# A change to a kernel

A Trainium2 kernel in Tile. Each change is traced through the code before it is run; then its result is given, and at the end why.

## The inputs

From the reference program:

~~~python
kernel_name = 'mk_conv_preact_d2_conv_nchw512_fcde54'
def setup_inputs(seed: int = 0):
    np.random.seed(seed)
    _w = jnp.asarray
    def _rec_inputs():
        import jax
        import jax.numpy as jnp
        _gk = jax.random.key(seed)
        x = -0.0002928 + 1 * jax.random.normal(jax.random.fold_in(_gk, 1), (8, 512, 32, 32), jnp.float32)
        return x
    x = _rec_inputs()
    def _L0_conv_setup():
        import jax, jax.numpy as jnp
        import numpy as np
        N_GROUPS = 32
        N_HEADS = 8
        GN_EPS = 1e-05
        key = jax.random.key(seed)
        k1, k2, k3 = jax.random.split(key, 3)
        B, C, H, W = (8, 512, 32, 32)
        x = jax.random.normal(k1, (B, C, H, W), dtype=jnp.float32)
        gn_w = jnp.ones((C,), dtype=jnp.float32)
        gn_b = jnp.zeros((C,), dtype=jnp.float32)
        qkv_w = jax.random.normal(k2, (3 * C, C), dtype=jnp.float32) * 0.02
        qkv_b = jnp.zeros((3 * C,), dtype=jnp.float32)
        proj_w = jax.random.normal(k3, (C, C), dtype=jnp.float32) * 0.02
        proj_b = jnp.zeros((C,), dtype=jnp.float32)
        return {'x': x, 'gn_w': gn_w, 'gn_b': gn_b, 'qkv_w': qkv_w, 'qkv_b': qkv_b, 'proj_w': proj_w, 'proj_b': proj_b}
    _L0_conv_all = _L0_conv_setup()
    _L0_conv_in = {k: v for k, v in _L0_conv_all.items() if k in ('gn_w', 'gn_b', 'qkv_w', 'qkv_b', 'proj_w', 'proj_b', )}
    del _L0_conv_all
    def _L1_conv_setup():
        import jax, jax.numpy as jnp
        import numpy as np
        B, C, H, W = (4, 512, 32, 32)
        HEADS = 8
        EPS = 1e-05
        key = jax.random.key(seed)
        ks = jax.random.split(key, 9)
        s = 1.0 / np.sqrt(C)
        return {'x': jax.random.normal(ks[0], (B, C, H, W), dtype=jnp.float32), 'w_q': jax.random.normal(ks[1], (C, C), dtype=jnp.float32) * s, 'w_k': jax.random.normal(ks[2], (C, C), dtype=jnp.float32) * s, 'w_v': jax.random.normal(ks[3], (C, C), dtype=jnp.float32) * s, 'w_head': jax.random.normal(ks[4], (HEADS, HEADS), dtype=jnp.float32) * (1.0 / np.sqrt(HEADS)), 'in_gamma': jnp.ones((HEADS,), dtype=jnp.float32) + 0.1 * jax.random.normal(ks[5], (HEADS,), dtype=jnp.float32), 'in_beta': 0.1 * jax.random.normal(ks[6], (HEADS,), dtype=jnp.float32), 'w_proj': jax.random.normal(ks[7], (C, C), dtype=jnp.float32) * s, 'b_proj': 0.02 * jax.random.normal(ks[8], (C,), dtype=jnp.float32)}
    _L1_conv_all = _L1_conv_setup()
    _L1_conv_in = {k: v for k, v in _L1_conv_all.items() if k in ('w_q', 'w_k', 'w_v', 'w_head', 'in_gamma', 'in_beta', 'w_proj', 'b_proj', )}
    del _L1_conv_all
    return {
        "x": x,
        "L0_conv_gn_w": _L0_conv_in["gn_w"],
        "L0_conv_gn_b": _L0_conv_in["gn_b"],
        "L0_conv_qkv_w": _L0_conv_in["qkv_w"],
        "L0_conv_qkv_b": _L0_conv_in["qkv_b"],
        "L0_conv_proj_w": _L0_conv_in["proj_w"],
        "L0_conv_proj_b": _L0_conv_in["proj_b"],
        "L1_conv_w_q": _L1_conv_in["w_q"],
        "L1_conv_w_k": _L1_conv_in["w_k"],
        "L1_conv_w_v": _L1_conv_in["w_v"],
        "L1_conv_w_head": _L1_conv_in["w_head"],
        "L1_conv_in_gamma": _L1_conv_in["in_gamma"],
        "L1_conv_in_beta": _L1_conv_in["in_beta"],
        "L1_conv_w_proj": _L1_conv_in["w_proj"],
        "L1_conv_b_proj": _L1_conv_in["b_proj"],
    }
~~~

## The kernel

This version passes the check below. Parts that the changes do not touch are left out, as marked.

~~~python
from contextlib import ExitStack
import concourse.bass as bass
import concourse.tile as tile
from concourse import mybir
from concourse.bass import ts
from concourse.masks import make_identity
from concourse._compat import with_exitstack
F32 = mybir.dt.float32
I32 = mybir.dt.int32
AF = mybir.ActivationFunctionType
ALU = mybir.AluOpType
AX = mybir.AxisListType
PSUM = bass.MemoryType.PSUM
DRAM = bass.MemoryType.DRAM
ENG = mybir.EngineType
P = 128
GN_CH = 16
EPS = 1e-5
Z_MAX, RZ_MAX = 1e17, 1e10
class Agenda:
    def __init__(self):
        self.work = {}
    def at(self, slot, fn):
        self.work.setdefault(slot, []).append(fn)
    def run(self, slot):
        for fn in self.work.pop(slot, []):
# ... lines 27 to 34 left out
):
    nc = tc.nc
    B, C, T = x_d.shape
# ... lines 38 to 41 left out
    D = C // H
    NCC = C // P
    NT = T // P
    FB = 512
    NFB = T // FB
    S0 = float(1.0 / (D ** 0.25))
    S1 = float(D ** -0.5)
    const = ctx.enter_context(tc.tile_pool(name="g_const", bufs=1))
# ... lines 50 to 54 left out
    stat = ctx.enter_context(tc.tile_pool(name="g_stat", bufs=2))
# ... lines 56 to 58 left out
    ps_a = ctx.enter_context(tc.tile_pool(name="g_ps_a", bufs=2, space=PSUM))
    def load_x(chunks):
        tiles = []
# ... lines 62 to 71 left out
    gnw = column("gnw", gn_w)
    gnb = column("gnb", gn_b)
    qkvb = column("qkvb", qkv_b)
# ... lines 75 to 86 left out
    for half in range(2):
        rows = slice(half * D, (half + 1) * D)
        nc.vector.tensor_copy(whs[rows], whv[rows, half])
# ... lines 90 to 95 left out
    w0 = weights("w0", qkv_wT)
# ... lines 97 to 103 left out
    ones = const.tile([P, P], F32, tag="ones", name="ones")
    nc.vector.memset(ones, 1.0)
    epst = const.tile([P, 1], F32, tag="epst", name="epst")
    nc.vector.memset(epst, EPS)
# ... lines 108 to 120 left out
    pbq = ps_a.tile([P, FB], F32, tag="acc", name="pbq")
    for oc in range(2 * NCC):
        for c in range(NCC):
            nc.tensor.matmul(
                pbq[:, oc : oc + 1], w0[:, c, ts(oc, P)], gnb[:, c : c + 1],
                start=(c == 0), stop=(c == NCC - 1),
            )
    nc.vector.tensor_add(bqk, pbq[:, : 2 * NCC], qkvb[:, : 2 * NCC])
    nc.vector.tensor_scalar_mul(bqk, bqk, S0)
    pbv = ps_a.tile([P, FB], F32, tag="acc", name="pbv")
    for c in range(NCC):
        gb = stat.tile([P, P], F32, tag="gb", name=f"gb_{c}")
        nc.vector.tensor_scalar_mul(gb, ones, gnb[:, c : c + 1])
        nc.tensor.matmul(
            pbv, gb, w0[:, c, 2 * C : 3 * C], start=(c == 0), stop=(c == NCC - 1)
        )
    nc.vector.tensor_add(bv, pbv, bv)
    def group_stats(x, nm):
# ... lines 139 to 144 left out
        means = stat.tile([P, NCC], F32, tag="means", name=f"means_{nm}")
        nc.vector.tensor_copy(means, mv[:, :, 0])
        pm = ps_a.tile([P, FB], F32, tag="acc", name=f"pm_{nm}")
        nc.tensor.matmul(pm[:, :NCC], gavg, means, start=True, stop=True)
        gm = stat.tile([P, NCC], F32, tag="gm", name=f"gm_{nm}")
        nc.vector.tensor_copy(gm, pm[:, :NCC])
        dm = stat.tile([P, NCC], F32, tag="dm", name=f"dm_{nm}")
        nc.vector.tensor_sub(dm, means, gm)
# ... lines 153 to 155 left out
        pv = ps_a.tile([P, FB], F32, tag="acc", name=f"pv_{nm}")
        nc.tensor.matmul(pv[:, :NCC], gavg, sq, start=True, stop=True)
        var = stat.tile([P, NCC], F32, tag="var", name=f"var_{nm}")
        nc.vector.tensor_copy(var, pv[:, :NCC])
        return gm, dm, var, inv_std(var, f"g_{nm}")
    def inv_std(var, nm):
        sd = stat.tile([P, var.shape[1]], F32, tag="sd", name=f"sd_{nm}")
        nc.scalar.activation(sd, var, AF.Sqrt, bias=epst)
        r = stat.tile([P, var.shape[1]], F32, tag="rstd", name=f"rstd_{nm}", bufs=4)
        nc.vector.reciprocal(r, sd)
        return r
    def normalize(dst, x, mean, scale):
        for c in range(NCC):
            nc.vector.tensor_scalar(
                dst[:, c], x[c], mean[:, c : c + 1], scale[:, c : c + 1],
                ALU.subtract, ALU.mult,
            )
    def project(w, o0, rhs, nm, evacuate):
        for oc in range(NCC):
            for f in range(NFB):
                ps = ps_a.tile([P, FB], F32, tag="acc", name=f"{nm}_{oc}_{f}")
# ... lines 177 to 183 left out
    def project_v(w, o0, n, v, nm, bias):
        for tk in range(NT):
            ps = ps_a.tile([P, FB], F32, tag="acc", name=f"{nm}_{tk}")
# ... lines 187 to 191 left out
            if bias is not None:
                nc.vector.tensor_add(v[:, tk], ps[:, :C], bias)
            elif tk % 2:
                nc.scalar.copy(v[:, tk], ps[:, :C])
            else:
                nc.vector.tensor_copy(v[:, tk], ps[:, :C])
    def attention(nm, groups, scores, weighted, squares=None):
        work = [(gi, h, i, j) for gi, (h, js) in enumerate(groups) for i, j in enumerate(js)]
        waiting = []
        aT = {}
        def back(gi, h, i, j, e):
# ... lines 203 to 205 left out
            for half in range(2):
# ... lines 207 to 210 left out
                dst = aT[gi][:, ts(half, n4), i]
                if half:
                    nc.scalar.copy(dst, pt)
                else:
                    nc.vector.tensor_copy(dst, pt)
            if i == len(js) - 1:
                weighted(gi, h, js, aT.pop(gi))
        for gi, h, i, j in work:
            ps = ps_s.tile([P, T], F32, tag="sc", name=f"sc_{nm}_{h}_{j}")
# ... lines 220 to 223 left out
            z = nmpool.tile([P, 1], F32, tag="z", name=f"z_{nm}_{h}_{j}")
            nc.scalar.activation(e, ps, AF.Exp, bias=mx, accum_out=z)
# ... lines 226 to 228 left out
            if squares is not None:
                nc.vector.tensor_mul(squares[:, H + h, j : j + 1], z, rz)
                junk = epool.tile([P, T], F32, tag="junk", name=f"junk_{nm}_{h}_{j}", bufs=1)
                nc.scalar.activation(
                    junk, e, AF.Square, accum_out=squares[:, h, j : j + 1]
# ... lines 234 to 239 left out
    gm, _, var, r1 = group_stats(x, f"0")
    v2 = stat.tile([P, NCC], F32, tag="v2", name=f"v2")
    nc.vector.tensor_mul(v2, var, r1)
    nc.vector.tensor_mul(v2, v2, r1)
    r2 = inv_std(v2, f"gg")
    sc = stat.tile([P, NCC], F32, tag="sc", name=f"scale")
    nc.vector.tensor_mul(sc, r1, r2)
    nc.vector.tensor_mul(sc, sc, gnw)
    n = act.tile([P, NCC, T], F32, tag="n", name=f"n0")
    normalize(n, x, gm, sc)
# ... lines 250 to 252 left out
    def evac_qk(dst, off):
        def go(oc, f, ps):
            bias = bqk[:, off + oc : off + oc + 1]
            if f % 2:
                nc.scalar.activation(dst[:, oc, ts(f, FB)], ps, AF.Identity, bias=bias, scale=S0)
            else:
                nc.vector.tensor_scalar(dst[:, oc, ts(f, FB)], ps, S0, bias, ALU.mult, ALU.add)
        return go
    project(w0, 0, n, f"pq0", evac_qk(q, 0))
    project(w0, C, n, f"pk0", evac_qk(k, NCC))
    project_v(w0, 2 * C, n, v, f"pv0", bv)
    normalize(n, x, gm, r1)
    def scores0(h, j, ps):
        r = slice((h % 2) * D, (h % 2) * D + D)
# ... lines 267 to 271 left out
    def weighted0(gi, h, js, aT):
        r = slice((h % 2) * D, (h % 2) * D + D)
        w = len(js) * P
        pa = ps_a.tile([P, FB], F32, tag="acc", name=f"pa0_{gi}")
        for c in range(NT):
            nc.tensor.matmul(
                pa[r, :w], v[:, c, ts(h, D)], aT[:, c].rearrange("p i q -> p (i q)"),
                start=(c == 0), stop=(c == NT - 1),
            )
        dst = n[r, h // 2, js[0] * P : js[0] * P + w]
        nc.vector.tensor_add(dst, pa[r, :w], dst)
# ... lines 283 to 286 left out
    def residual(bias):
        def go(oc, f, ps):
            dst = x[oc][:, ts(f, FB)]
            nc.vector.scalar_tensor_tensor(dst, ps, bias[:, oc : oc + 1], dst, ALU.add, ALU.add)
        return go
    project(wp0, 0, n, f"pp0", residual(pb0))
    gm, dm, _, r1 = group_stats(x, f"1")
    y = act.tile([P, NCC, T], F32, tag="n", name=f"y1")
    normalize(y, x, gm, r1)
# ... lines 296 to 299 left out
    def evac_q(oc, f, ps):
        src = ps.rearrange("p (i j) -> p j i", j=NT)
        dst = q[:, oc, :, ts(f, fi)]
        if f % 2:
            nc.scalar.copy(dst, src)
        else:
            nc.vector.tensor_copy(dst, src)
    def evac_k(oc, f, ps):
        if f % 2:
            nc.scalar.copy(k[:, oc, ts(f, FB)], ps)
# ... lines 310 to 315 left out
    nc.vector.tensor_mul(ys, dm, r1)
    nc.vector.tensor_scalar_mul(ys, ys, float(T))
    pvs = ps_a.tile([P, FB], F32, tag="acc", name=f"pvs")
    for h in range(H):
        for half in range(2):
            for c in range(NCC):
                nc.tensor.matmul(
                    pvs[half * D : half * D + D, h : h + 1],
                    wv[:, c, ts(h, D)], ys[:, c : c + 1],
# ... lines 325 to 329 left out
    squares = stat.tile([P, 2 * H, NT], F32, tag="squares", name=f"squares")
    pairs = [(0, 2), (1, 3), (4, 6), (5, 7)]
    qs = {}
    def scores1(g, j, ps):
        js = next(p for p in pairs if j in p)
        i = js.index(j)
        if i == 0:
            t = qspool.tile([P, NCC, 2, P], F32, tag="qs", name=f"qs_{g}_{j}")
            for c in range(NCC):
                nc.gpsimd.tensor_scalar(
                    t[:, c], q[:, c, js[0] : js[1] + 1 : 2], whs[:, g, c : c + 1], S1,
                    ALU.mult, ALU.mult,
# ... lines 342 to 349 left out
    def weighted1(gi, h, js, aT):
        r = slice((js[0] % 2) * D, (js[0] % 2) * D + D)
        pa = ps_a.tile([P, 2, P], F32, tag="acc", name=f"pa1_{gi}", padded_shape=[P, 4, P])
        for c in range(NT):
            nc.tensor.matmul(
                pa[r], v[:, c, ts(h, D)], aT[:, c],
# ... lines 356 to 358 left out
    attention(
        f"l1", [(g, p) for g in range(H) for p in pairs], scores1, weighted1, squares
    )
    red = stat.tile([P, 2 * H], F32, tag="red", name=f"red")
    nc.vector.reduce_sum(red, squares, axis=AX.X)
    pr = ps_a.tile([P, FB], F32, tag="acc", name=f"pr")
    nc.tensor.matmul(pr[:, : 2 * H], ones, red, start=True, stop=True)
# ... lines 366 to 368 left out
    var = stat.tile([P, H], F32, tag="ivar", name=f"ivar")
    nc.vector.tensor_mul(var, mean, mean)
    nc.vector.tensor_sub(var, mom[:, :H], var)
    a = inv_std(var, f"i")
# ... lines 373 to 377 left out
    for h in range(H):
        nc.vector.tensor_scalar(
            o[:, :, h], o[:, :, h], a[:, h : h + 1], cv[:, h : h + 1], ALU.mult, ALU.add
# ... lines 381 to 406 left out
):
    nc = tc.nc
    B, C, T = x_d.shape
    H = w_head.shape[0]
    D = C // H
    NCC = C // P
    NT = T // P
    FB = 512
    NFB = T // FB
    S0 = float(1.0 / (D ** 0.25))
    S1 = float(D ** -0.5)
    NR = 8
    Q8 = D // H
    const = ctx.enter_context(tc.tile_pool(name="const", bufs=1))
# ... lines 421 to 432 left out
    gnw = column("gnw", gn_w)
    gnb = column("gnb", gn_b)
    qkvb = column("qkvb", qkv_b)
# ... lines 436 to 443 left out
    ones = const_tile("ones", [P, P])
    nc.vector.memset(ones, 1.0)
# ... lines 446 to 462 left out
    with tc.tile_pool(name="ps_w", bufs=1, space=PSUM) as ps_w:
# ... lines 464 to 487 left out
    def rsqrt(pool, v, nm, w, steps=3):
        def t(s, dt=F32):
            return pool.tile([P, w], dt, tag=f"rs{s}_{w}", name=f"rs{s}_{nm}")
        sh = t("i", I32)
        nc.vector.tensor_scalar(sh, v.bitcast(I32), 1, None, ALU.arith_shift_right)
        g = t("g", I32)
        nc.vector.tensor_scalar(g, sh, -1.0, float(0x5F3759DF), ALU.mult, ALU.add)
        y = g.bitcast(F32)
        hv = t("h")
        nc.vector.tensor_scalar_mul(hv, v, -0.5)
        for s in range(steps):
            u = t("u")
            nc.vector.tensor_mul(u, y, y)
            nc.vector.tensor_mul(u, u, hv)
            yn = t(f"y{s}")
            nc.vector.scalar_tensor_tensor(yn, u, 1.5, y, ALU.add, ALU.mult)
            y = yn
        return y
    class GroupStats:
        def __init__(self, pool, psum, mv, nm, keep=3):
            self.keep = keep
            self.pool, self.psum, self.mv, self.nm = pool, psum, mv, nm
            self.w = mv.shape[1]
        def tile(self, tag, bufs=None):
            return self.pool.tile([P, self.w], F32, tag=tag, name=f"{tag}_{self.nm}", bufs=bufs)
        def means(self):
            self.m = self.tile("gs_m")
            nc.vector.tensor_copy(self.m, self.mv[:, :, 0])
            self.pm = self.psum(f"pm_{self.nm}")
            nc.tensor.matmul(self.pm[:, :self.w], gavg, self.m, start=True, stop=True)
        def squares(self):
            self.gm = self.tile("gs_gm", self.keep)
            nc.vector.tensor_copy(self.gm, self.pm[:, :self.w])
            self.dm = self.tile("gs_dm", self.keep)
            nc.vector.tensor_sub(self.dm, self.m, self.gm)
            sq = self.tile("gs_sq")
            nc.vector.tensor_mul(sq, self.dm, self.dm)
            nc.vector.tensor_add(sq, sq, self.mv[:, :, 1])
            self.pv = self.psum(f"pv_{self.nm}")
            nc.tensor.matmul(self.pv[:, :self.w], gavg, sq, start=True, stop=True)
        def root(self):
            self.var = self.tile("gs_var")
            nc.vector.tensor_copy(self.var, self.pv[:, :self.w])
            ve = self.tile("gs_ve")
            nc.vector.tensor_scalar_add(ve, self.var, EPS)
            y = rsqrt(self.pool, ve, self.nm, self.w)
            self.r1 = self.tile("gs_r1", self.keep)
            nc.vector.tensor_copy(self.r1, y)
    def channel_stats(pool, x, mv, nm):
        bn = pool.tile([P, NFB, 6], F32, tag="bn", name=f"bn_{nm}")
        for f in range(NFB):
            nc.vector.bn_stats(bn[:, f], x[:, ts(f, FB)])
        nc.vector.bn_aggr(mv, bn.rearrange("p f s -> p (f s)"))
    with ExitStack() as l0:
        xpool = l0.enter_context(tc.tile_pool(name="xpool", bufs=2))
        wpool = l0.enter_context(tc.tile_pool(name="wpool", bufs=1))
        act = l0.enter_context(tc.tile_pool(name="act", bufs=1))
        epool = l0.enter_context(tc.tile_pool(name="epool", bufs=7))
        zpool = l0.enter_context(tc.tile_pool(name="zpool", bufs=2))
        stat = l0.enter_context(tc.tile_pool(name="stat", bufs=2))
        ps_s = l0.enter_context(tc.tile_pool(name="ps_s", bufs=2, space=PSUM))
        ps_a = l0.enter_context(tc.tile_pool(name="ps_a", bufs=1, space=PSUM))
        def small_psum(nm):
            return ps_a.tile([P, FB], F32, tag="small", name=nm)
        def score_psum(nm):
            return ps_s.tile([P, 2, FB], F32, tag="s", name=nm)
        def load_x(b):
            tiles = []
            for c in range(NCC):
                t = xpool.tile([P, T], F32, tag=f"x{c}", name=f"x_{b}_{c}")
                nc.sync.dma_start(out=t, in_=x_d[b, ts(c, P), :])
                tiles.append(t)
            return tiles
        xs = {0: load_x(0)}
        def load_weights(t, src, o0, o1):
            for c in range(NCC):
                nc.scalar.dma_start(out=t[:, c, o0:o1], in_=src[ts(c, P), o0:o1])
        w0 = wpool.tile([P, NCC, 3 * C], F32, tag="w0", name="w0")
        wp0 = wpool.tile([P, NCC, C], F32, tag="wp0", name="wp0")
        for part in (1, 2, 0):
# ... lines 568 to 600 stand in the diff
                    channel_stats(stat, xs[b][c], mv[:, c], f"0_{b}_{c}")
            else:
                sums = stat.tile([P, 2, NCC], F32, tag="xsum", name=f"xsum_{b}")
                neg = stat.tile([P, NCC], F32, tag="xneg", name=f"xneg_{b}")
                def first(c):
                    junk = zpool.tile([P, T], F32, tag="junk", name=f"junk0_{b}_{c}", bufs=1)
                    nc.scalar.activation(
                        junk, xs[b][c], AF.Identity, accum_out=sums[:, 0, c : c + 1]
                    )
                def second(c):
                    junk = zpool.tile([P, T], F32, tag="junk", name=f"junk1_{b}_{c}", bufs=1)
                    nc.scalar.activation(
                        junk, xs[b][c], AF.Square, bias=neg[:, c : c + 1],
                        accum_out=sums[:, 1, c : c + 1],
                    )
                def moments(m):
                    nc.vector.tensor_scalar_mul(mv[:, :, m], sums[:, m], 1.0 / T)
                    if m == 0:
                        nc.vector.tensor_scalar_mul(neg, sums[:, 0], -1.0 / T)
                for c in range(NCC):
                    agenda.at(slot + 2 * c, lambda c=c: first(c))
# ... lines 622 to 659 stand in the diff
                if scale is None:
                    nc.scalar.copy(dst, ps)
                else:
                    nc.scalar.activation(dst, ps, AF.Identity, bias=bias, scale=scale)
            else:
                if scale is None:
                    nc.vector.tensor_copy(dst, ps)
                else:
                    nc.vector.tensor_scalar(dst, ps, scale, bias, ALU.mult, ALU.add)
        def channels(w, o0, rhs, nm, oc):
            ps = score_psum(f"{nm}_{oc}")
            for f in range(NFB):
                for c in range(NCC):
                    nc.tensor.matmul(
                        ps[:, f], w[:, c, o0 + oc * P : o0 + (oc + 1) * P],
                        rhs[:, c, ts(f, FB)],
                        start=(c == 0), stop=(c == NCC - 1),
                    )
            return ps
        def qk0(b, which, oc):
            tiles, o0 = (q_t, 0) if which == "q" else (k_t, NCC)
            if oc == 0:
                tiles[b] = act.tile([P, NCC, T], F32, tag=which, name=f"{which}0_{b}")
            ps = channels(w0, o0 * P, n_t[b], f"p{which}0_{b}", oc)
            evac(
                oc, tiles[b][:, oc], ps.rearrange("p f t -> p (f t)"), S0,
                bq[:, o0 // NCC, oc : oc + 1],
            )
        def v0(b, i):
            if i == 0:
                v_t[b] = act.tile([P, NT, C], F32, tag="v", name=f"v0_{b}")
            ps = score_psum(f"pv0_{b}_{i}")
            for m in range(2):
                for c in range(NCC):
                    nc.tensor.matmul(
                        ps[:, m], n_t[b][:, c, ts(2 * i + m, P)], w0[:, c, 2 * C :],
                        start=(c == 0), stop=(c == NCC - 1),
                    )
            evac(i, v_t[b][:, 2 * i : 2 * i + 2], ps)
        def out0(b, oc):
            ps = channels(wp0, 0, xa_t[b], f"pp0_{b}", oc)
            x = xs[b][oc]
            nc.vector.scalar_tensor_tensor(
                x, ps.rearrange("p f t -> p (f t)"), pb0[:, oc : oc + 1], x, ALU.add, ALU.add
            )
            nc.sync.dma_start(out=x1_d[b][ts(oc, P), :], in_=x)
            channel_stats(stat, x, mvs[:, b, oc], f"o0_{b}_{oc}")
        NG = NT
        NI = NFB * (H // 2) * NG
        def attention0(b, agenda):
            q, k, v = q_t[b], k_t[b], v_t[b]
            e, acc, u, zacc, zc, rzb = {}, {}, {}, {}, {}, {}
            def scores(i):
                f, hp, kc = i // (NG * H // 2), i // NG % (H // 2), i % NG
                ps = score_psum(f"s0_{b}_{i}")
                for c in range(2):
                    for m in range(2):
                        r = slice(m * D, m * D + D)
                        k0 = kc * P + c * D
                        nc.tensor.matmul(
                            ps[c * D : c * D + D, m], k[r, hp, k0 : k0 + D], q[r, hp, ts(f, FB)],
                            start=True, stop=True,
                        )
                e[i] = epool.tile([P, 2, FB], F32, tag="e", name=f"e0_{b}_{i}")
                nc.scalar.activation(e[i], ps, AF.Exp)
            def sums(i):
                g, kc = i // NG, i % NG
                if kc == 1:
                    zacc[g] = zpool.tile([P, 2, FB], F32, tag="zacc", name=f"zacc_{b}_{g}")
                    nc.vector.tensor_add(zacc[g], e[i - 1], e[i])
                elif kc > 1:
                    nc.vector.tensor_add(zacc[g], zacc[g], e[i])
            def values(i):
                g, hp, kc = i // NG, i // NG % (H // 2), i % NG
                if kc == 0:
                    acc[g] = [
                        ps_a.tile([P, FB], F32, tag=f"a{a}", name=f"a0_{b}_{g}_{a}", bufs=2 - a)
                        for a in range(2)
                    ]
                for a in range(2):
                    rows = slice(a * D, a * D + D)
                    for m in range(2):
                        nc.tensor.matmul(
                            acc[g][a][m * D : m * D + D], v[rows, kc, ts(2 * hp + m, D)],
# ... lines 744 to 768 stand in the diff
                nc.vector.reciprocal(rz, zs)
                zd = dram.tile([2, FB], F32, tag=f"zd0_{b}_{g}", name=f"zd0_{b}_{g}")
                nc.sync.dma_start(out=zd, in_=rz)
                rzb[g] = zpool.tile([P, FB], F32, tag="rzb", name=f"rzb_{b}_{g}")
                for m in range(2):
                    nc.sync.dma_start(
                        out=rzb[g][m * D : m * D + D], in_=zd[m].partition_broadcast(D)
                    )
                col = b * H + g
                junk = stat.tile([P, T // P], F32, tag="junk0", name=f"junkz_{b}_{g}")
                nc.vector.tensor_scalar(
                    junk, zs, 1.0, 0.0, ALU.mult, ALU.add, accum_out=chk[:, 1, col : col + 1]
                )
                r2 = stat.tile([P, T // P], F32, tag="r20", name=f"r2_{b}_{g}")
                nc.vector.scalar_tensor_tensor(
                    r2, rz, 1.0 / RZ_MAX, rz, ALU.mult, ALU.mult,
                    accum_out=chk[:, 0, col : col + 1],
# ... lines 786 to 794 stand in the diff
                    scores(i + 1)
                if i >= 2:
                    for w in (i - 2, i - 1):
                        values(w)
                        sums(w)
                    if (i - 1) % NG == NG - 1:
                        g = (i - 1) // NG
                        agenda.at(i + 2, lambda g=g: totals(g))
                        agenda.at(i + 6, lambda g=g: reciprocals(g))
# ... lines 804 to 836 stand in the diff
                for i in range(4):
                    qk0(b + 1, "k", i)
                    ag.run(slot)
                    slot += 1
                for i in range(4):
                    v0(b + 1, i)
            ag.flush()
            for oc in range(NCC):
                out0(b, oc)
            if b + 1 < B:
                for i in range(4):
                    qk0(b + 1, "q", i)
    with ExitStack() as l1:
        ypool = l1.enter_context(tc.tile_pool(name="ypool", bufs=1))
        qopool = l1.enter_context(tc.tile_pool(name="qopool", bufs=1))
        kvpool = l1.enter_context(tc.tile_pool(name="kvpool", bufs=1))
        rawpool = l1.enter_context(tc.tile_pool(name="rawpool", bufs=2))
        wtpool = l1.enter_context(tc.tile_pool(name="wtpool", bufs=1))
        repool = l1.enter_context(tc.tile_pool(name="repool", bufs=2 * NR))
        epool = l1.enter_context(tc.tile_pool(name="epool1", bufs=2))
        e2pool = l1.enter_context(tc.tile_pool(name="e2pool", bufs=3))
        zpool = l1.enter_context(tc.tile_pool(name="zpool1", bufs=1))
        stat = l1.enter_context(tc.tile_pool(name="stat1", bufs=2))
        gstat = l1.enter_context(tc.tile_pool(name="gstat", bufs=1))
        ps_a = l1.enter_context(tc.tile_pool(name="ps1_a", bufs=1, space=PSUM))
        ps_m = l1.enter_context(tc.tile_pool(name="ps1_m", bufs=3, space=PSUM))
        QB = T // NQB
        KB = 2 * P
        NKB = T // KB
        NX = 2 * NQB * NKB
        QLAG = NX // NQB
        R_ORDER = (0, 4, 1, 5, 2, 6, 3, 7)
        MLAG = 4
        def m_psum(nm):
            return ps_m.tile([P, 2, FB], F32, tag="m", name=nm)
        def small_psum1(nm):
            return m_psum(nm)[:, 0]
        y_t, qo_t, k_t, v_t, w_t = {}, {}, {}, {}, {}
        def load_w(key, src, chunks=range(NCC)):
            tag = {"v": "wtB", "p": "wp"}.get(key[0], "wtA")
            for c in chunks:
                if c == 0:
                    w_t[key] = wtpool.tile(
                        [P, NCC, C], F32, tag=tag, name=f"w{key[0]}_{key[1]}"
                    )
                nc.sync.dma_start(out=w_t[key][:, c], in_=src[ts(c, P)])
        def load_y(b, chunks=range(NCC)):
            for c in chunks:
                if c == 0:
                    y_t[b] = ypool.tile([P, NCC, T], F32, tag="y", name=f"y_{b}")
                nc.sync.dma_start(out=y_t[b][:, c], in_=x1_d[b][ts(c, P), :])
        gs = GroupStats(
            gstat, small_psum1, mvs.rearrange("p b c s -> p (b c) s"), "1", keep=1
        )
        gs.means()
        gs.squares()
        gs.root()
        gneg = const_tile("gneg", [P, B * NCC])
        nc.vector.scalar_tensor_tensor(gneg, gs.gm, -1.0, gs.r1, ALU.mult, ALU.mult)
        ys = gstat.tile([P, B, NCC], F32, tag="ys", name="ys")
        nc.vector.scalar_tensor_tensor(
            ys.rearrange("p b c -> p (b c)"), gs.dm, float(T), gs.r1, ALU.mult, ALU.mult
        )
        def normalize1(b, chunks=range(NCC)):
            for c in chunks:
                i = b * NCC + c
                y = y_t[b][:, c]
                if c % 2:
                    nc.scalar.activation(
                        y, y, AF.Identity, bias=gneg[:, i : i + 1], scale=gs.r1[:, i : i + 1]
                    )
                else:
                    nc.vector.tensor_scalar(
                        y, y, gs.gm[:, i : i + 1], gs.r1[:, i : i + 1],
                        ALU.subtract, ALU.mult,
# ... lines 912 to 927 left out
        def k_leave():
            for b, oc, ps in k_half.due:
                nc.scalar.copy(k_t[b][:, oc, :FB], ps[:, 0])
# ... lines 931 to 933 left out
        def v_pair(b, i):
# ... lines 935 to 944 left out
            nc.scalar.copy(v_t[b][:, 2 * i], ps[:, 0])
            nc.vector.tensor_copy(v_t[b][:, 2 * i + 1], ps[:, 1])
        vs = const_tile("vs", [P, H, B])
        def v_sums():
            ps = m_psum("pvs")
            w = w_t["v", 0]
            pv = ps[:, 0, : H * B].rearrange("p (g b) -> p g b", b=B)
            for g in range(H):
                for c in range(NCC):
                    for two in range(2):
                        nc.tensor.matmul(
                            pv[two * D : two * D + D, g], w[:, c, ts(g, D)], ys[:, :, c],
                            start=(c == 0), stop=(c == NCC - 1),
                        )
            nc.vector.tensor_copy(vs, pv)
        def q_chunk(b, oc):
# ... lines 961 to 970 left out
            for f in range(NFB):
                src = ps[:, f].rearrange("p (r i j) -> p j i r", r=NR, i=Q8)
                dst = qo_t[b][:, :, oc, ts(f, D)].rearrange("p j (i r) -> p j i r", r=NR)
                if f:
                    nc.scalar.copy(dst, src)
                else:
                    nc.vector.tensor_copy(dst, src)
# ... lines 978 to 985 left out
        def out1(b, oc):
# ... lines 987 to 998 left out
            nc.vector.scalar_tensor_tensor(
                x, ps.rearrange("p f t -> p (f t)"), pb1[:, oc : oc + 1], x, ALU.add, ALU.add
# ... lines 1001 to 1004 left out
        class Attention1:
# ... lines 1006 to 1008 left out
            def scores(self, x, i):
# ... lines 1010 to 1013 left out
                pv = ps.rearrange("p m (j k) -> p m j k", j=2)
                for j in range(2):
                    for c in range(2):
                        for m in range(2):
                            r = slice(m * D, m * D + D)
                            nc.tensor.matmul(
                                pv[c * D : c * D + D, m, j],
                                qo_t[b][r, 2 * qb + j, hp, ts(c, D)],
# ... lines 1022 to 1025 left out
                dst = self.raw[t][:, 2 * hp : 2 * hp + 2]
                if i == 0 and (x < MLAG or x % 2):
                    nc.vector.tensor_copy(dst, pv)
                else:
                    nc.scalar.copy(dst, pv)
# ... lines 1031 to 1037 left out
            def mix(self, y, j):
# ... lines 1039 to 1042 left out
                for r in R_ORDER:
                    for c in range(2):
                        k0 = kc * P + c * D
                        for a in range(2):
                            rows = slice(a * D, a * D + D)
                            nc.tensor.matmul(
                                ps[c * D : c * D + D, a, ts(r, D)],
                                self.re[t, r][rows, j, k0 : k0 + D],
                                wmix[rows].rearrange("p g i -> p (g i)"),
# ... lines 1052 to 1054 left out
            def squares(self, y, j):
                if y % QLAG == 0:
                    if j == 0:
                        self.z = zpool.tile([P, 2, T], F32, tag="z", name=f"z_{self.b}_{y}")
                        self.z2 = zpool.tile([P, 2, T], F32, tag="z2", name=f"z2_{self.b}_{y}")
# ... lines 1060 to 1074 left out
            def values(self, y):
                b, t, kc = self.b, y // 2, y % 2
                kc = t % NKB * 2 + kc
                if kc == 0:
                    self.acc = [
                        ps_a.tile([P, 2, QB], F32, tag=f"a{w}", name=f"a1_{b}_{y}_{w}")
# ... lines 1081 to 1083 left out
                for g in range(H):
                    w, s, two = g // 4, g // 2 % 2, g % 2
                    nc.tensor.matmul(
                        self.acc[w][two * D : two * D + D, s].rearrange(
                            "p (c i) -> p c i", i=Q8
                        ),
                        v_t[b][:, kc, ts(g, D)], e[:, g],
# ... lines 1091 to 1093 left out
            def leave(self, qb):
                for w in range(2):
                    for two in range(2):
                        for j in range(2):
                            src = self.acc[w][two * D : two * D + D, :, ts(j, P)]
                            dst = out_view(self.b)[j * D : j * D + D, qb].rearrange(
                                "p (a two t) -> p two a t", two=2, t=P
                            )[:, two, 2 * w : 2 * w + 2]
                            if w:
                                nc.vector.tensor_copy(dst, src)
                            else:
                                nc.scalar.copy(dst, src)
            def totals(self, qb):
                ps = m_psum(f"t_{self.b}_{qb}")
                row = e2pool.tile([P, 2, FB], F32, tag="e2", name=f"row_{self.b}_{qb}")
                for m, z in ((1, self.z2), (0, self.z)):
                    for c in range(4):
                        nc.tensor.matmul(
# ... lines 1112 to 1114 left out
                            ones[:, :32],
# ... lines 1116 to 1118 left out
                nc.vector.tensor_copy(row[:, 1], ps[:, 1])
                nc.scalar.copy(row[:, 0], ps[:, 0])
                self.rows = []
                for m in range(2):
                    c = stat.tile([P, 16], F32, tag=f"c{m}", name=f"c{m}_{self.b}_{qb}")
                    nc.sync.dma_start(out=c, in_=row[0::32, m])
                    self.rows.append(c)
            def reciprocals(self, qb):
                b = self.b
                zc, z2c = self.rows
# ... lines 1129 to 1132 left out
                self.rzb = zpool.tile([P, T], F32, tag="rzb", name=f"rzb_{b}_{qb}")
                for two in range(2):
                    nc.sync.dma_start(
                        out=self.rzb[two * D : two * D + D], in_=zd[two].partition_broadcast(D)
# ... lines 1137 to 1139 left out
                nc.vector.tensor_scalar(
                    junk, zc, 1.0, 0.0, ALU.mult, ALU.add, accum_out=chk[:, 1, col : col + 1]
                )
                r2 = stat.tile([P, 16], F32, tag="r2", name=f"r2_{b}_{qb}")
                nc.vector.scalar_tensor_tensor(
                    r2, rz, 1.0 / RZ_MAX, rz, ALU.mult, ALU.mult,
# ... lines 1146 to 1149 left out
                nc.vector.scalar_tensor_tensor(
                    r2, r2, RZ_MAX, z2c, ALU.mult, ALU.mult, accum_out=self.s2[:, qb : qb + 1]
                )
            def divide(self, qb):
                dst = out_view(self.b)[:, qb]
                nc.vector.tensor_mul(dst, dst, self.rzb)
            def instance(self):
                b = self.b
                s = stat.tile([P, 1], F32, tag="is", name=f"is_{b}")
# ... lines 1159 to 1162 left out
            def instance_end(self):
                b = self.b
                ps = small_psum1(f"pi_{b}")
                nc.tensor.matmul(ps[:, :H], ones, self.sb, start=True, stop=True)
                var = stat.tile([P, H], F32, tag="ivar", name=f"ivar_{b}")
                nc.vector.tensor_scalar(
                    var, ps[:, :H], 1.0 / (T * T), EPS - 1.0 / (T * T), ALU.mult, ALU.add
                )
                r = rsqrt(stat, var, f"i_{b}", H)
# ... lines 1172 to 1174 left out
                nc.vector.scalar_tensor_tensor(
                    self.cv, self.A, -1.0 / T, bet8, ALU.mult, ALU.add
                )
                nc.vector.tensor_mul(self.cv, self.cv, vs[:, :, b])
            def affine(self, g):
                o = out_view(self.b)[:, :, ts(g, P)]
                A, cv = self.A[:, g : g + 1], self.cv[:, g : g + 1]
                if g % 2:
                    nc.scalar.activation(o, o, AF.Identity, bias=cv, scale=A)
                else:
                    nc.vector.tensor_scalar(o, o, A, cv, ALU.mult, ALU.add)
            def half_step(self, x, ag):
# ... lines 1187 to 1191 left out
                if 0 <= w < NX:
                    self.squares(w, 0)
# ... lines 1194 to 1196 left out
                if 0 <= w < NX:
                    self.squares(w, 1)
# ... lines 1199 to 1211 left out
                if 0 <= w < NX:
                    self.values(w)
                    self.e.pop(w)
                    if w % QLAG == QLAG - 1:
                        qb = w // QLAG
                        self.totals(qb)
                        if qb < NQB - 1:
                            ag.at(x + 2, lambda: self.reciprocals(qb))
                            ag.at(x + 5, lambda: self.divide(qb))
                ag.run(x)
# ... lines 1222 to 1233 left out
        for oc in range(NCC):
            q_chunk(0, oc)
        NV = NT // 4
        for b in range(B):
            more = b + 1 < B
            a = Attention1(b)
            ag = Agenda()
            for i in range(NV):
                ag.at(1, lambda i=i: v_pair(b, NV + i))
            if more:
                for c in range(NCC):
                    ag.at(6 + 2 * c, lambda c=c: load_y(b + 1, [c]))
                    ag.at(14 + 2 * c, lambda c=c: load_w(("k", b + 1), wkT, [c]))
                    ag.at(22 + 2 * c, lambda c=c: load_w(("v", b + 1), wvT, [c]))
                    ag.at(24 + c, lambda c=c: normalize1(b + 1, [c]))
                for i in range(2 * NCC):
                    ag.at(NX + i // 2, lambda i=i: k_half(b + 1, i))
            for x in range(NX + MLAG + 1):
                a.half_step(x, ag)
# ... lines 1253 to 1255 left out
            ag.flush()
# ... lines 1257 to 1278 left out
        nc.tensor.matmul(pf[:, 0:1], ones, good, start=True, stop=True)
# ... lines 1280 to 1331 left out
~~~

## The check

Each version is built for the chip and then run in the instruction-level simulator with its race detector on. The run must end, and the outputs must be finite and agree with the reference within bounds. A version can fail by a data race, a semaphore race, a deadlock, NaN or inf, wrong values, a read of memory that it has not written, or a refusal by the build. The simulator fills memory that was never written with NaN and refuses most reads of bytes that still belong to an earlier tile. Tile gives a tile its slot at its first write; tiles of one tag take their slots in the order in which the code first writes them, while other ready work may be reordered; a deadlock over slots is found when the kernel is built. The race detector takes semaphore waits and drains, with what follows from them, as order. Queue order serves between TensorE's matmuls and transposes, except in the row-tile case below; on another engine it does not order a compute instruction's write after an earlier compute instruction's read, whatever the distance. It also counts as data races, when nothing orders them, two engines on one PSUM bank and 32-partition quadrant, reads included; two matmuls from different row tiles of one tiling mode into one bank and quadrant; and two Pool instructions in which different Q7 cores both read or both write the same 16 partitions, the cores being counted from each operand's start partition. A wait on an engine's compute instruction covers its earlier compute instructions. Most reads of SBUF or PSUM bytes last written under another tensor's name are refused, padding included.

## Change 1, to the kernel above

~~~diff
--- before.py
+++ after.py
@@ -568,33 +568,28 @@
             load_weights(w0, qkv_wT, part * C, part * C + C)
         load_weights(wp0, proj_wT, 0, C)
         bq = wpool.tile([P, 3, NCC], F32, tag="bq", name="bq")
-        def bias0(part):
-            pbq = small_psum(f"pbq_{part}")
-            for oc in range(NCC):
-                for c in range(NCC):
-                    nc.tensor.matmul(
-                        pbq[:, oc : oc + 1], w0[:, c, ts(part * NCC + oc, P)], gnb[:, c : c + 1],
-                        start=(c == 0), stop=(c == NCC - 1),
-                    )
-            dst = bq[:, part]
-            nc.vector.tensor_add(dst, pbq[:, :NCC], qkvb[:, part * NCC : part * NCC + NCC])
-            if part < 2:
-                nc.vector.tensor_scalar_mul(dst, dst, S0)
+        nc.vector.tensor_copy(bq.rearrange("p i c -> p (i c)"), qkvb)
+        nc.vector.tensor_scalar_mul(bq[:, :2], bq[:, :2], S0)
         st0 = {}
         n_t, xa_t, q_t, k_t, v_t = {}, {}, {}, {}, {}
         def stats0(b, agenda, slot):
             mv = stat.tile([P, NCC, 2], F32, tag="mv", name=f"mv_{b}")
             gs = GroupStats(stat, small_psum, mv, f"0_{b}")
             def scale():
-                gs.root()
-                v2 = stat.tile([P, NCC], F32, tag="v2", name=f"v2_{b}")
-                nc.vector.tensor_mul(v2, gs.var, gs.r1)
-                nc.vector.tensor_mul(v2, v2, gs.r1)
-                nc.vector.tensor_scalar_add(v2, v2, EPS)
-                r2 = rsqrt(stat, v2, f"gg_{b}", NCC)
+                var = stat.tile([P, NCC], F32, tag="gvar", name=f"gvar_{b}")
+                nc.vector.tensor_copy(var, gs.pv[:, :NCC])
+                ve = stat.tile([P, 2, NCC], F32, tag="gve", name=f"gve_{b}")
+                nc.vector.tensor_scalar_add(ve[:, 0], var, EPS)
+                nc.vector.tensor_scalar(
+                    ve[:, 1], var, 1.0 + EPS, EPS * EPS, ALU.mult, ALU.add
+                )
+                y = rsqrt(stat, ve.rearrange("p i c -> p (i c)"), f"g_{b}", 2 * NCC)
+                gs.r1 = y[:, :NCC]
                 gs.sc = stat.tile([P, NCC], F32, tag="sc", name=f"scale_{b}")
-                nc.vector.tensor_mul(gs.sc, gs.r1, r2)
-                nc.vector.tensor_mul(gs.sc, gs.sc, gnw)
+                nc.vector.tensor_mul(gs.sc, y[:, NCC:], gnw)
+                gs.nn = stat.tile([P, NCC], F32, tag="nn", name=f"nn_{b}")
+                nc.vector.tensor_mul(gs.nn, gs.gm, gs.sc)
+                nc.vector.tensor_sub(gs.nn, gnb, gs.nn)
                 st0[b] = gs
             if b == 0:
                 for c in range(NCC):
@@ -622,38 +617,30 @@
                     agenda.at(slot + 10 + 2 * c, lambda c=c: second(c))
                 agenda.at(slot + 8, lambda: moments(0))
                 agenda.at(slot + 18, lambda: moments(1))
-            agenda.at(slot + 20, gs.means)
-            agenda.at(slot + 22, gs.squares)
-            agenda.at(slot + 24, scale)
+            agenda.at(slot + 23, gs.means)
+            agenda.at(slot + 25, gs.squares)
+            agenda.at(slot + 27, scale)
         def bias_xa(b):
             gs = st0[b]
             gs.nb = stat.tile([P, NCC], F32, tag="nb", name=f"nb_{b}")
             nc.vector.tensor_mul(gs.nb, gs.gm, gs.r1)
             nc.vector.tensor_sub(gs.nb, bq[:, 2], gs.nb)
-        def normalize0(b, c, eng):
+        def normalize0(b, c):
             if c == 0:
                 n_t[b] = act.tile([P, NCC, T], F32, tag="n", name=f"n_{b}")
             gs = st0[b]
-            if eng is None:
-                neg = stat.tile([P, 1], F32, tag="nneg", name=f"nneg_{b}_{c}")
-                nc.vector.scalar_tensor_tensor(
-                    neg, gs.gm[:, c : c + 1], -1.0, gs.sc[:, c : c + 1], ALU.mult, ALU.mult
-                )
-                nc.scalar.activation(
-                    n_t[b][:, c], xs[b][c], AF.Identity, bias=neg, scale=gs.sc[:, c : c + 1]
-                )
-                return
-            eng.tensor_scalar(
-                n_t[b][:, c], xs[b][c], gs.gm[:, c : c + 1], gs.sc[:, c : c + 1],
-                ALU.subtract, ALU.mult,
-            )
+            dst, sc, nn = n_t[b][:, c], gs.sc[:, c : c + 1], gs.nn[:, c : c + 1]
+            if b == 0 and c % 2 == 0:
+                nc.vector.tensor_scalar(dst, xs[b][c], sc, nn, ALU.mult, ALU.add)
+            else:
+                nc.scalar.activation(dst, xs[b][c], AF.Identity, bias=nn, scale=sc)
         def start_xa(b, c):
             if c == 0:
                 xa_t[b] = act.tile([P, NCC, T], F32, tag="xa", name=f"xa_{b}")
             gs = st0[b]
-            nc.gpsimd.tensor_scalar(
-                xa_t[b][:, c], xs[b][c], gs.r1[:, c : c + 1], gs.nb[:, c : c + 1],
-                ALU.mult, ALU.add,
+            nc.scalar.activation(
+                xa_t[b][:, c], xs[b][c], AF.Identity,
+                bias=gs.nb[:, c : c + 1], scale=gs.r1[:, c : c + 1],
             )
         def evac(i, dst, ps, scale=None, bias=None):
             if i % 2:
@@ -744,25 +731,32 @@
                             e[i][rows, m], start=(kc == 0), stop=(kc == NG - 1),
                         )
                 if kc == NG - 1:
-                    u[g] = zpool.tile([P, FB], F32, tag="u", name=f"u_{b}_{g}", bufs=3)
-                    nc.scalar.copy(u[g], acc[g][1])
+                    u[g] = [
+                        zpool.tile([P, FB], F32, tag=f"u{a}", name=f"u_{b}_{g}_{a}")
+                        for a in range(2)
+                    ]
+                    for a in (1, 0):
+                        nc.scalar.copy(u[g][a], acc[g][a])
             def totals(g):
-                z = score_psum(f"z_{b}_{g}")
+                z = [
+                    ps_a.tile([P, FB], F32, tag="a0", name=f"z_{b}_{g}", bufs=2),
+                    small_psum(f"z_{b}_{g}_1"),
+                ]
                 for a in range(2):
                     rows = slice(a * D, a * D + D)
                     for m in range(2):
                         nc.tensor.matmul(
-                            z[m * D : m * D + D, a], ones[rows, :D], zacc[g][rows, m],
+                            z[a][m * D : m * D + D], ones[rows, :D], zacc[g][rows, m],
                             start=True, stop=True,
                         )
                 row = zpool.tile([P, 2, FB], F32, tag="row", name=f"row0_{b}_{g}", bufs=1)
-                nc.scalar.copy(row[:, 0], z[:, 0])
-                nc.vector.tensor_copy(row[:, 1], z[:, 1])
+                nc.scalar.copy(row[:, 0], z[0])
+                nc.vector.tensor_copy(row[:, 1], z[1])
                 zc[g] = stat.tile([P, 2, T // P], F32, tag="zc", name=f"zc_{b}_{g}")
                 for a in range(2):
                     nc.sync.dma_start(out=zc[g][:, a], in_=row[0::D, a])
             def reciprocals(g):
-                nc.vector.tensor_add(u[g], acc[g][0], u[g])
+                nc.vector.tensor_add(u[g][0], u[g][0], u[g][1])
                 zs = stat.tile([P, T // P], F32, tag="zs", name=f"zs_{b}_{g}")
                 nc.vector.tensor_add(zs, zc[g][:, 0], zc[g][:, 1])
                 rz = stat.tile([P, T // P], F32, tag="rz0", name=f"rz_{b}_{g}")
@@ -786,9 +780,9 @@
                 )
             def finish(g):
                 hp, f = g % (H // 2), g // (H // 2)
-                nc.vector.tensor_mul(u[g], u[g], rzb[g])
+                nc.vector.tensor_mul(u[g][0], u[g][0], rzb[g])
                 dst = xa_t[b][:, hp, ts(f, FB)]
-                nc.vector.tensor_add(dst, dst, u[g])
+                nc.vector.tensor_add(dst, dst, u[g][0])
             for i in range(0, NI + 2, 2):
                 if i < NI:
                     scores(i)
@@ -804,33 +798,27 @@
                         agenda.at(i + 10, lambda g=g: finish(g))
                 agenda.run(i)
                 agenda.run(i + 1)
-        bias0(1)
         first = Agenda()
         stats0(0, first, 0)
         first.flush()
         for c in range(NCC):
-            if c % 2:
-                normalize0(0, c, None)
-            else:
-                normalize0(0, c, nc.vector)
+            normalize0(0, c)
         for i in range(4):
             qk0(0, "k", i)
-        bias0(2)
         for i in range(4):
             v0(0, i)
-        bias0(0)
         for i in range(4):
             qk0(0, "q", i)
         for b in range(B):
             ag = Agenda()
             ag.at(1, lambda: bias_xa(b))
             for c in range(NCC):
-                ag.at(2 + c, lambda c=c: start_xa(b, c))
+                ag.at(2 + 2 * c, lambda c=c: start_xa(b, c))
             if b + 1 < B:
                 ag.at(4, lambda: xs.__setitem__(b + 1, load_x(b + 1)))
                 stats0(b + 1, ag, 12)
                 for c in range(NCC):
-                    ag.at(40 + 4 * c, lambda c=c: normalize0(b + 1, c, nc.gpsimd))
+                    ag.at(44 + 4 * c, lambda c=c: normalize0(b + 1, c))
             attention0(b, ag)
             slot = NI + 2
             if b + 1 < B:
~~~

### Trace

1. Diff hunks, in order.
 - `bias0` goes. `bq` is now filled by one copy of `qkvb`, and parts 0 and 1 are scaled by `S0`.
 - `scale` drops `gs.root()`. It adds tags `gvar`, `gve`, `nn` and rsqrt tags of width 8. `gs.r1` becomes a view of the rsqrt result.
 - The agenda entries for means, squares and scale move from slot+20/22/24 to +23/25/27.
 - `normalize0` and `start_xa` leave Pool for ACT (DVE for even c at b == 0).
 - `values` copies both accumulators to SBUF under tags `u0` and `u1`.
 - `totals` takes its sums from PSUM tags `a0` and `small`, not the score tile.
 - `reciprocals` and `finish` work on `u[g][0]`.
 - The `bias0` calls go. `start_xa` moves to slots 2+2c and `normalize0` to 44+4c.

2. Is the algebra the same? Before, r1 = (var+e)^-1/2 and r2 = (var/(var+e)+e)^-1/2, so r1·r2 = (var + e·(var+e))^-1/2 = (var(1+e)+e²)^-1/2. The new `ve[:, 1]` is `var, 1.0 + EPS, EPS * EPS, ALU.mult, ALU.add`, the same quantity. `sc` is that times `gnw`.

3. The gnb term: before, n = (x-gm)·sc and `bias0` added W·gnb. Now `nn` = gnb - gm·sc and n = x·sc + nn, so W·n already carries W·gnb. For q and k the remaining bias is qkvb·S0, added after the projection is scaled by S0. For v, `v0` evacuates with no bias. W_v·gnb now sits in v, passes through weights that sum to one after `rzb`, and `bq[:, 2]` still enters through `nb`. The total is unchanged.

4. Shapes: C = 512, NCC = 4. `qkvb` was indexed up to 3·4 = 12 columns and qkv_b holds 1536 = 12·128 values, so the copy into `bq.rearrange("p i c -> p (i c)")`, [P,12], matches. `bq[:, :2]` is [P,2,4] scaled in place on DVE.

5. rsqrt: v is now the rearranged [P,8] view, and `v.bitcast(I32)` is called on it where earlier calls passed a whole tile. Views and tiles are used interchangeably in the code, and I32 and F32 have one size. How `bitcast` treats a view is not printed. The eight values are contiguous and both halves are written before the call. The rsqrt of batch b+1 runs in iteration b; its view is last read by `bias_xa` and `start_xa` at slots 1 to 8 of iteration b+1. The `rsy2_8` tag has two buffers and the next write comes at slot 39 of that iteration, into the other one.

6. Can tag `small` (one bank) deadlock, now that `totals` writes it? NG = 8, NI = 2·4·8 = 64. The condition `(i - 1) % NG == NG - 1` holds at i = 8, 16, ..., 64, so `totals` runs at 10, 18, 26, 34, 42, 50, 58, 66. With slot = 12, means is at 35, squares at 37, scale at 39.
 - At i = 34, run(34) does totals(3), whose `nc.vector.tensor_copy(row[:, 1], z[1])` frees the bank; run(35) then writes `pm`.
 - At 37 `pm` is read and `pv` written; at 39 `pv` is copied to `gvar`; totals(4) follows at 42.
 - No `totals` falls between a write of pm or pv and its reader. The old slots 32/34/36 would have put one inside; the move avoids that.

7. Tag `a0`, two banks. acc0 is first written at i = 2 and copied out at i = 8. At i = 10, `values(8)` writes acc1 in the second bank, then totals(0) writes z0 in acc0's bank, free after `nc.scalar.copy(u[g][a], acc[g][a])`. At i = 18 acc2 needs a bank: z0 was drained by the row copy and acc1 by the copy at 16. The middle group repeats this. At the end totals(7) comes at 66, after acc7's copy at 64, and no later acc of this batch follows. No reader depends on a write queued behind it. The list makes `a0` with bufs=2, equal to 2 - a for a = 0.

8. PSUM banks: ps_s 2·2 = 4, a0 2, a1 1, small 1, so 8, as before.

9. Row tiles: do two row tiles meet in one bank? In `totals`, a = 0 uses partitions 0–63 and writes only z[0]; a = 1 uses 64–127 and writes only z[1]. They lie in separate banks; the Trainium skill's PSUM page says that different row tiles cannot access the same bank at the same time. Each m writes 64 partitions, so all 128 are written before the copies. Across reuse of a bank (pm after z[1]), the release waits on the copy, which itself waited on the matmuls.

10. u tags: u0 and u1 have two buffers each. u[g] is written at 8(g+1) and last read at `finish`, 10 later; u[g+2] is written 16 later. Group 7 at i = 64 needs group 5's slot, finished at 58. Both names are written by the copies before `reciprocals` reads them at +6.

11. xa and n: `start_xa` at 2, 4, 6, 8 precedes finish(0) at 18, so `dst` in finish is written. `nb` comes from slot 1. `normalize0` for b+1 at 44..56 follows scale at 39 and the x load at 4, and precedes qk0 "k" after the loop. ACT takes per-partition bias and scale, legal for SBUF operands; Pool instructions removed carried no explicit waits.

12. SBUF: xpool 32 KiB, w0 and wp0 32, act 5·16 = 80, epool 28; zpool is zacc 8, row 4, junk 4, rzb 4, u 8 = 28. Sum 200 KiB = 204800 B, was 198 KiB. stat: bn 128, mv/xsum/xneg 192, gs 320, rs 448, gvar/gve/sc/nn/nb 320, small four 256, zc 128 = 1792 B; `bq` 64. That makes 206656 against about 208 KiB, leaving about 6,200 B for const. Printed const tiles (ones 512, gvar averaging matrix 512, mvs 256, vs 256, gneg 128, small columns) stay well below that; other lines are left out, so the total cannot be closed.

13. Correction to step 12: the averaging matrix is `gavg`, not a gvar tile; the sum stands.

14. Weighing: the riskiest new access is z[1] in the single `small` bank beside pm and pv, closed by the slots 34/35, 37, 39, 42. The residual doubts are SBUF space and `bitcast` on a view. The forecast is a pass.

Verdict before the run: it passes the check (chance of passing: 87 in 100).

### Result

The version passed the check. It also gave the right result on a Trainium2 chip.

## Why change 1 passed

A near version deadlocked:

~~~text
DeadlockException: Deadlock detected!
Tile z_0_3_1_949 (needed by I-952, InstMatmult from kernel.py::748) is waiting for a slot of tag 'small' of pool 'ps_a' (bufs=1); all of that tag's slots are held by pv_0_1_944.
If the tiles on a line above must be live at the same time, raise bufs= for their tag or give some of them another tag.
  line 1316, in kernel: with _tile.TileContext(nc) as tc:
~~~

From that version to this one:

~~~diff
--- before.py
+++ after.py
@@ -618,7 +618,7 @@
                 agenda.at(slot + 8, lambda: moments(0))
                 agenda.at(slot + 18, lambda: moments(1))
-            agenda.at(slot + 20, gs.means)
-            agenda.at(slot + 22, gs.squares)
-            agenda.at(slot + 24, scale)
+            agenda.at(slot + 23, gs.means)
+            agenda.at(slot + 25, gs.squares)
+            agenda.at(slot + 27, scale)
         def bias_xa(b):
             gs = st0[b]
@@ -819,5 +819,5 @@
                 stats0(b + 1, ag, 12)
                 for c in range(NCC):
-                    ag.at(40 + 4 * c, lambda c=c: normalize0(b + 1, c))
+                    ag.at(44 + 4 * c, lambda c=c: normalize0(b + 1, c))
             attention0(b, ag)
             slot = NI + 2
~~~

The riskiest place is tag `small`, one PSUM bank. `totals` now takes it through `small_psum(f"z_{b}_{g}_1")`, beside `pm` and `pv` of the next batch's statistics. With slot 12 and NG 8, `totals` runs at 10, 18, 26, 34, 42 and so on. The new entries put `gs.means` at 35, `gs.squares` at 37 and `scale` at 39. So `z` of group 3 is drained by `nc.vector.tensor_copy(row[:, 1], z[1])` before `pm` is written, and `nc.vector.tensor_copy(var, gs.pv[:, :NCC])` reads `pv` before group 4 asks for the bank at 42.

The near version had 32, 34 and 36. `stats0` registers its entries before `attention0`, so at 34 `gs.squares` wrote `pv` and then `totals(3)` asked for `z`. The copy that frees `pv` comes only at 36. The message names exactly this: `z_0_3_1_949` waits while `pv_0_1_944` holds the only slot. Likely that copy was stuck behind work that needs `z`; the message does not name that link.

The deciding rule comes from code and message: with one slot, a tile's last reader must not be stuck behind work that needs the tag's next tile. The kernel before the change was safe at the old slots because its `totals` used `score_psum`.

The trace in hindsight. The forecast was right. Step 6 decided it: it listed the `totals` slots, placed 35, 37 and 39 between 34 and 42, and said that "The old slots 32/34/36 would have put one inside", which the near version's message confirms.

One label is false: step 12's "gvar averaging matrix"; the averaging matrix is `gavg`, as step 13 corrects. The sums recount: 200 KiB, 1792 B, 206656 B and about 6,200 B left. Step 12 pads each tile to 32 bytes a partition without saying so, and its const total rests on left-out lines. Step 5 left open `v.bitcast(I32)` on a rearranged view. The pass settles that the space suffices and that the build takes this view; the chip run also gave the right result.

To carry over. When a change moves a tile onto a one-slot PSUM tag that other scheduled work also uses, list the agenda slots of every write and last read on that tag, with registration order within a slot, and check that no first write falls between another tile's write and its last read.
